# A change to a kernel

A Trainium2 kernel in raw Bass. Each change is traced through the code before it is run; then its result is given, and at the end why.

## The inputs

From the reference program:

~~~python
kernel_name = 'mk_flamingo_gated_d1_seqx_r4_0e9701'
~~~

The reference program's inputs, by name, type and shape:

~~~text
x: float32 [8, 256, 256]
ctx_1024: float32 [8, 256, 256]
mask_BxSxS2_ik1: int32 [8, 256, 256]
g_xattn: float32 [1]
g_ffn: float32 [1]
L0_xattn_Wq: float32 [256, 256]
L0_xattn_bq: float32 [256]
L0_xattn_Wk: float32 [256, 256]
L0_xattn_bk: float32 [256]
L0_xattn_Wv: float32 [256, 256]
L0_xattn_bv: float32 [256]
L0_xattn_ln_gamma: float32 [256]
L0_xattn_ln_beta: float32 [256]
L0_ffn_wqkv: float32 [2, 256, 1536]
L0_ffn_q_scale: float32 [2, 64]
L0_ffn_k_scale: float32 [2, 64]
L0_ffn_wo: float32 [2, 512, 256]
L0_ffn_ln_g: float32 [2, 256]
L0_ffn_ln_b: float32 [2, 256]
L0_ffn_w1: float32 [2, 256, 1364]
L0_ffn_b1: float32 [2, 1364]
L0_ffn_w2: float32 [2, 682, 256]
L0_ffn_b2: float32 [2, 256]
~~~

## The kernel

This version passes the check below. Parts that the changes do not touch are left out, as marked.

~~~python
from contextlib import ExitStack
import concourse.bass as bass
from concourse import mybir
P = 128
F32 = mybir.dt.float32
F32R = mybir.dt.float32r
I32 = mybir.dt.int32
ALU = mybir.AluOpType
ACT = mybir.ActivationFunctionType
AX = mybir.AxisListType
NEG = -1.0e30
LN_EPS = 1e-5
L2_EPS2 = 1e-24
HEADS, DH = 8, 64
QK_SCALE = 8.0
FMAX_DMA = 16
def wait(eng, semaphore, value):
    if isinstance(value, int) and value <= 0:
# ... lines 19 to 21 left out
    for semaphore, value in waits:
        wait(eng, semaphore, value)
    eng.sem_inc(passed, 1)
def build(nc, x, ctx_in, mask, g_xattn, g_ffn, Wq, bq, Wk, bk, Wv, bv, ln_gamma, ln_beta,
          wqkv, q_scale, k_scale, wo, ln_g, ln_b, w1, b1, w2, b2, rot_tab, win_mask, ident_in, shift_in, out):
    NB, S, D = x.shape
    T = S // P
    KC = D // P
    DEPTH = wqkv.shape[0]
    INNER = HEADS * DH
    PAIRS = HEADS // 2
    HID = w2.shape[1]
    HC = (HID + P - 1) // P
    HT = HID - (HC - 1) * P
    hrows = [P] * (HC - 1) + [HT]
    HF = HID - HT
    GT = P // 2
    W1C = 2 * HF + GT + HT
    STEPS = DEPTH * NB
    XSCALE = float(D) ** -0.5
    YTC = S + 3
# ... lines 43 to 48 stand in the diff
        def sb(name, shape, dt=F32):
            return st.enter_context(nc.sbuf_tensor(name, shape, dt))
        def sem(name):
            return st.enter_context(nc.semaphore(name))
        wqkv_hl = [sb(f"wqkv_{n}", [P, KC, 3 * INNER], F32R) for n in ("hi", "lo")]
        wo_hl = [sb(f"wo_{n}", [P, PAIRS, D], F32R) for n in ("hi", "lo")]
        w1_hl = [sb(f"w1_{n}", [P, KC, W1C], F32R) for n in ("hi", "lo")]
        w2_hl = [sb(f"w2_{n}", [P, HC, D], F32R) for n in ("hi", "lo")]
        ident = sb("ident", [P, P])
        shift = sb("shift", [P, 2 * P])
        wmask = sb("wmask", [P, 3 * P])
        rtab = sb("rtab", [P, T, 2, 2 * DH])
        qks = sb("qks", [P, DEPTH, 2 * DH])
        tc_sb = [sb(f"tc_sb{l}", [P, T, 2, DH]) for l in range(DEPTH)]
        ts_sb = [sb(f"ts_sb{l}", [P, T, 2, DH]) for l in range(DEPTH)]
        bqk = sb("bqk", [P, 2, KC])
# ... lines 65 to 67 left out
        b2_bc = [sb(f"b2_bc{l}", [P, D]) for l in range(DEPTH)]
        lgb = sb("lgb", [P, DEPTH, 2, KC])
        b1_sb = sb("b1_sb", [P, DEPTH, 2, HC])
# ... lines 71 to 78 left out
        wq_sb, wk_sb, wv_sb = (arena[:, XTILES + i, :].rearrange("p (k d) -> p k d", k=KC) for i in range(3))
# ... lines 80 to 82 left out
        for c in (KC * 3 * INNER, PAIRS * D, KC * W1C, HC * D):
# ... lines 84 to 86 left out
        wqkv_raw, wo_raw, w1_raw, w2_raw = (
            raw[:, cols[i]:cols[i + 1]].rearrange("p (k n) -> p k n", k=k)
            for i, k in enumerate((KC, PAIRS, KC, HC)))
# ... lines 90 to 95 left out
        yT = [sb(f"yT_{n}", [P, KC * YTC], F32R) for n in ("hi", "lo")]
# ... lines 97 to 108 left out
        mn, ls, rl = (sb(n, [P, HEADS, T]) for n in ("mn", "ls", "rl"))
        oT = [sb(f"oT_{n}", [P, PAIRS, S], F32R) for n in ("hi", "lo")]
        x1 = sb("x1", [P, T, D])
        hst = sb("hst", [P, T, 2, 6])
        hmv = sb("hmv", [P, T, 2])
        hrs = sb("hrs", [P, T])
        hmr = sb("hmr", [P, T])
        table_touch = sb("table_touch", [P, 2])
        hn = sb("hn", [P, T, D])
        hT = [sb(f"hT_{n}", [P, KC, S], F32R) for n in ("hi", "lo")]
        gl = sb("gl", [P, 2, S])
        u_pair = sb("u_pair", [P, 2, S])
# ... lines 121 to 126 stand in the diff
            return ps[:, i, :]
        def halves(i):
            return ps[:, i, :].rearrange("p (t n) -> p t n", t=2)
        ident_loaded, wx_in, cst_in, rot_in, cst2_in, wa_in, wb_in, wc_in = (
            sem(n) for n in ("ident_loaded", "wx_in", "cst_in", "rot_in", "cst2_in", "wa_in", "wb_in", "wc_in"))
        wa_high, wb_high, wc_high = sem("wa_high"), sem("wb_high"), sem("wc_high")
        wa_low, wb_low, wc_low = sem("wa_low"), sem("wb_low"), sem("wc_low")
# ... lines 134 to 139 stand in the diff
        dve_passed, pool_passed = sem("dve_passed"), sem("pool_passed")
        x_loaded, c_loaded, m_loaded, xres_loaded = (
            sem(n) for n in ("x_loaded", "c_loaded", "m_loaded", "xres_loaded"))
        xmid_stored, y_stored = sem("xmid_stored"), sem("y_stored")
        stats, var, eps_add, rstd_done = (
            [sem(f"{n}_{k}") for k in ("x", "ctx", "mid")] for n in ("stats", "var", "eps", "rstd"))
        (xn_done, c_tr, xn_tr, cT_done, xnT_done, k_mm, q_mm, v_mm, kT_x, qT_x,
         v_x, s_mm, mb_done, smax, nbx, exp_x, rlx, p_tr, pT_x, ctx_mm, xc_done, tn_done, tg_done,
         xmid_done, xrb_done, y_done_x) = (sem(n) for n in (
             "xn_done", "c_tr", "xn_tr", "cT_done", "xnT_done", "k_mm", "q_mm",
             "v_mm", "kT_x", "qT_x", "v_x", "s_mm", "mb_done", "smax", "nbx", "exp_x", "rlx", "p_tr",
             "pT_x", "ctx_mm", "xc_done", "tn_done", "tg_done", "xmid_done", "xrb_done", "y_done_x"))
        ynext_in, yres_in, xm_in, res_stored = (
            sem(n) for n in ("ynext_in", "yres_in", "xm_in", "res_stored"))
        (y_tr, sh_mm, yT_high, yT_done, qk_mm, v_mm2, sq_done, ss_done, ssc_done, rn_done, rot_done, sum_done, ksum_done,
         ks_done, v_done, o_high, hT_high, u_raw, u_high, qk_tr, q_done, k_done, s_mm2, mn_done, e_done, rl_done,
         pn_done, pt_tr, pT_done, pv_mm, o_done, wo_mm, x1_done, hbn_a, hbn, heps, hrstd, hneg_done, hshift_done, hn_done, h_tr,
         hT_done, up_mm, gl_done, u_done, xb_done, dn_mm, yo_done, res_done) = (sem(n) for n in (
# ... lines 158 to 160 left out
             "mn_done", "e_done", "rl_done", "pn_done", "pt_tr", "pT_done", "pv_mm", "o_done",
             "wo_mm", "x1_done", "hbn_a", "hbn", "heps", "hrstd", "hneg_done", "hshift_done", "hn_done", "h_tr", "hT_done", "up_mm",
             "gl_done", "u_done", "xb_done", "dn_mm", "yo_done", "res_done"))
        block = st.enter_context(nc.Block())
        def rows(ap):
            return ap.rearrange("(t p) d -> p t d", p=P)
        def flat(t):
            return t[:].rearrange("p t d -> p (t d)")
        def run_x(eng, turn, between=lambda b: None):
            for b in range(NB + 2):
                turn(b, b < NB, 1 <= b <= NB, b >= 2, b < NB - 1)
                if b <= NB:
# ... lines 173 to 178 stand in the diff
                        arena[:, 0:8, :].rearrange("p (k i) n -> p k (i n)", k=KC)[:, :, 0:W1C],
                        pT[:].rearrange("p a n -> p (a n)")[:, 0:HC * D].rearrange("p (k n) -> p k n", k=HC)]
            return [wqkv_raw, wo_raw, w1_raw, w2_raw]
        def pieces(l, part):
            full = raws(l)
            if part == "wa":
                found = []
                for j in range(3):
                    c = slice(j * INNER, (j + 1) * INNER)
                    found.append((full[0][:, :, c], wqkv_hl[0][:, :, c], wqkv_hl[1][:, :, c]))
                return found + [(full[1], wo_hl[0][:], wo_hl[1][:])]
            if part == "wb":
                return [(full[2][:, k, :], w1_hl[0][:, k, :], w1_hl[1][:, k, :]) for k in range(KC)]
            return [(full[3][0:r, c, :], w2_hl[0][0:r, c, :], w2_hl[1][0:r, c, :])
                    for c, r in ((slice(0, HC - 1), P), (slice(HC - 1, HC), HT))]
# ... lines 194 to 205 left out
        def _(sp):
# ... lines 207 to 226 left out
            for l in range(DEPTH):
# ... lines 228 to 230 left out
            for l in range(DEPTH):
                small += [(b2_bc[l][:], b2[l, :].partition_broadcast(P)),
                          (lgb[:, l, 0, :], ln_g[l, :].rearrange("(k p) -> p k", p=P)),
                          (lgb[:, l, 1, :], ln_b[l, :].rearrange("(k p) -> p k", p=P))]
                for half in range(2):
                    o = half * HID
                    q = half * GT
                    small += [(b1_sb[:, l, half, 0:HC - 1],
                               b1[l, o:o + HID - HT].rearrange("(c p) -> p c", p=P)),
                              (b1_sb[q:q + HT, l, half, HC - 1:HC],
                               b1[l, o + HID - HT:o + HID].unsqueeze(1))]
            assert 16 * len(small[12:]) == CONSTS
            for dst, src in small[:7]:
                sp.dma_start(dst, src, allow_slow_non_contiguous=True).then_inc(cst_in, 16)
            def load_layer(l, part):
# ... lines 246 to 250 left out
                elif part == 2:
                    w1_of = w1[l].rearrange("(k p) n -> p k n", p=P)
                    for to, of, n in ((0, 0, HF), (HF, HID, HF), (2 * HF, HF, GT), (2 * HF + GT, HID + HF, HT)):
                        sp.dma_start(w1_to[:, :, to:to + n], w1_of[:, :, of:of + n]).then_inc(wb_in, 16)
                else:
                    sp.dma_start(w2_to[:, 0:HC - 1, :],
                                 w2[l, 0:HID - HT, :].rearrange("(c p) n -> p c n", p=P)).then_inc(wc_in, 16)
                    sp.dma_start(w2_to[0:HT, HC - 1, :], w2[l, HID - HT:HID, :]).then_inc(wc_in, 16)
            def load_constants(which):
                for dst, src in which:
                    sp.dma_start(dst, src, allow_slow_non_contiguous=True).then_inc(cst2_in, 16)
            def turn(b, project, weigh, finish, ahead):
# ... lines 263 to 286 left out
                if b == 1:
                    load_layer(0, 1)
                    for dst, src in small[7:12]:
                        sp.dma_start(dst, src, allow_slow_non_contiguous=True).then_inc(rot_in, 16)
# ... lines 291 to 295 left out
            def load_residual(n):
                wait(sp, xmid_done, n)
                sp.dma_start(x_res, rows(x[n])).then_inc(xres_loaded, 16)
            def store_y(n):
                sp.dma_start(ystream[n], arena[:, 7 if n == NB - 1 else 16, :]).then_inc(y_stored, 16)
            def store_mid(n):
                sp.wait_ge(xmid_done, n + 1)
                sp.dma_start(xmid[n], arena[:, 15, :]).then_inc(xmid_stored, 16)
            def first_input():
                sp.wait_ge(y_stored, 16)
                sp.dma_start(flat(y_next), ystream[0]).then_inc(ynext_in, 16)
            sp.wait_ge(xn_done, T)
# ... lines 308 to 313 stand in the diff
                    sp.wait_ge(ctx_mm, NB)
                    load_layer(1, 2)
                if isinstance(s, int) and s == 1:
                    sp.wait_ge(y_done_x, T * (NB - 1))
                    store_y(NB - 2)
                    store_mid(NB - 1)
                    sp.wait_ge(y_last_done, T)
                    store_y(NB - 1)
                    sp.wait_ge(xmid_stored, 16 * NB)
                    sp.wait_ge(y_stored, 16 * NB)
                    sp.wait_ge(wb_low, KC)
                    for part in (0, 1, 3):
                        load_layer(1, part)
                if la is not None:
                    wait(sp, x1_done, s)
                    sp.dma_start(flat(y_res), ystream[s]).then_inc(yres_in, 16)
                    if not (isinstance(s, int) and s == STEPS - 1):
                        wait(sp, y_tr, s + 1)
                        if la == 0:
                            wait(sp, res_stored, 16 * f)
                        else:
# ... lines 335 to 340 stand in the diff
                    sp.wait_ge(res_done, f)
                    sp.dma_start(arena[:, XTILES + 2, :], xmid[f - NB]).then_inc(xm_in, 16)
                if lf is not None:
                    sp.wait_ge(res_done, s)
                    sp.dma_start(rows(out[f - NB]) if lf else ystream[f + NB].rearrange("p (t d) -> p t d", t=T),
                                 yo).then_inc(res_stored, 16)
            run_steps(sp, step)
            sp.wait_ge(res_stored, 16 * STEPS)
        @block.tensor
        def _(pe):
            mm = nc.tensor.matmul
            def transpose_rows(src, b):
                for k in range(KC):
                    for t in range(T):
                        last = nc.tensor.transpose(bank(b)[:, k * S + t * P:k * S + t * P + P],
                                                   src[:, t, k * P:(k + 1) * P], ident[:])
                return last
            def split_product(out, lhsT, rhs, start, stop):
                for i, (a, b) in enumerate(((0, 0), (0, 1), (1, 0))):
                    last = mm(out, lhsT(a), rhs(b), start=(start and i == 0), stop=(stop and i == 2))
                return last
            pe.wait_ge(ident_loaded, 16)
            def project_T(w, src, b, done):
                for m in range(KC):
                    for k in range(KC):
                        last = mm(bank(b)[:, m * S:(m + 1) * S], w[:, k, m * P:(m + 1) * P],
                                  src[:, k, :], start=(k == 0), stop=(k == KC - 1))
                last.then_inc(done, 1)
            def score(b):
                pe.wait_ge(kT_x, KC * (b + 1))
                pe.wait_ge(qT_x, KC * (b + 1))
                wait(pe, smax, T * b)
                for qt in range(T):
                    for k in range(KC):
                        last = mm(bank(5)[:, qt * S:(qt + 1) * S], xqT[:, k, qt * P:(qt + 1) * P],
                                  xkT[:, k, :], start=(k == 0), stop=(k == KC - 1))
                last.then_inc(s_mm, 1)
            def transpose_probs(b):
                pe.wait_ge(exp_x, T * (b + 1))
                wait(pe, pT_x, b)
                for kt in range(T):
                    for qt in range(T):
                        last = nc.tensor.transpose(bank(6)[:, kt * S + qt * P:kt * S + qt * P + P],
                                                   xp[:, qt, kt * P:(kt + 1) * P], ident[:])
                last.then_inc(p_tr, 1)
            def weigh_values(b):
# ... lines 387 to 389 left out
                for qt in range(T):
                    for kt in range(T):
                        last = mm(bank(7)[:, qt * D:(qt + 1) * D], xpT[:, kt, qt * P:(qt + 1) * P],
                                  xv[:, kt, :], start=(kt == 0), stop=(kt == T - 1))
                last.then_inc(ctx_mm, 1)
            def turn(b, project, weigh, finish, ahead):
# ... lines 396 to 406 left out
                if project:
                    if isinstance(b, int) and b == 0:
                        pe.wait_ge(wx_in, 48)
                    pe.wait_ge(cT_done, b + 1)
                    wait(pe, kT_x, KC * b)
                    project_T(wk_sb, cT, 2, k_mm)
                    wait(pe, v_x, b)
                    for t in range(T):
                        for k in range(KC):
                            last = mm(bank(4)[:, t * D:(t + 1) * D], cT[:, k, t * P:(t + 1) * P],
                                      wv_sb[:, k, :], start=(k == 0), stop=(k == KC - 1))
                    last.then_inc(v_mm, 1)
                if weigh:
                    transpose_probs(b - 1)
                if project:
                    pe.wait_ge(xnT_done, b + 1)
                    wait(pe, qT_x, KC * b)
# ... lines 424 to 429 left out
            pe.wait_ge(cT_done, NB)
            transpose_rows(y_next, 0).then_inc(y_tr, 1)
            def up_parts(c):
                if c < HC - 1:
                    return [(c * P, P, 0), (HF + c * P, P, 1)]
                return [(2 * HF, GT + HT, 0)]
            def bias_products(l):
                pe.wait_ge(wb_in, 16 * WB_PARTS * (l + 1))
                if l:
                    pe.wait_ge(v_done, T)
                else:
# ... lines 441 to 452 stand in the diff
                def project(t, parts):
                    i = 0 if t == 0 else 3
                    if t == 0 and 0 in parts:
                        pe.wait_ge(yT_done, s + 1)
                        if isinstance(s, int) and s == 0:
                            pe.wait_ge(xnT_done, NB)
                            pe.wait_ge(kT_x, KC * NB)
                            pe.wait_ge(qT_x, KC * NB)
                            pe.wait_ge(v_x, NB)
                    elif 0 in parts:
                        wait(pe, pT_done, HEADS * s)
                    for j in parts:
# ... lines 465 to 469 left out
                        if t == 0 and isinstance(s, int) and s in (0, NB):
                            pe.wait_ge(wa_low, FIRST * la + j + 1)
                        o = bank(i + j) if j < 2 else bank(2 + 4 * t)
                        for k in range(KC):
                            c0 = k * YTC - k + t * P
                            last = split_product(o, lambda a: yT[a][:, c0:c0 + P],
                                                 lambda a: wqkv_hl[a][:, k, j * INNER:(j + 1) * INNER],
                                                 k == 0, k == KC - 1)
                        last.then_inc((qk_mm, qk_mm, v_mm2)[j], 1)
                def up(c):
                    i = 5 + c % 2
                    if c == 0:
                        pe.wait_ge(hT_done, s)
                        if lf == 1 or (isinstance(s, int) and s == 1):
                            pe.wait_ge(wb_low, KC * (lf + 1))
# ... lines 485 to 492 left out
                    for o, r, n in up_parts(c):
                        for k in range(KC):
                            last = split_product(ps[0:r, i, n * S:(n + 1) * S],
                                                 lambda a: w1_hl[a][:, k, o:o + r], lambda a: hT[a][:, k, :],
                                                 k == 0, k == KC - 1)
                    last.then_inc(up_mm, 1)
                def tr_heads(t, j):
# ... lines 500 to 504 left out
                    for c in range(PAIRS):
                        last = nc.tensor.transpose(bank(i + j)[:, c * P:(c + 1) * P],
                                                   t1[:, t, j * INNER + c * P:j * INNER + (c + 1) * P],
                                                   ident[:])
                    last.then_inc(qk_tr, 1)
                def scores_own(pair):
                    for h in (2 * pair, 2 * pair + 1):
                        if h >= SB:
                            pe.wait_ge(mn_done, T * (HEADS * s + h - SB + 1))
                    for h in (2 * pair, 2 * pair + 1):
                        r = slice(h % 2 * DH, h % 2 * DH + DH)
                        mm(bank(h % SB)[:, 0:P], qT[r, pair, 0:P], kT[r, pair, 0:P], start=True, stop=True)
                def scores_both(pair):
                    for h in (2 * pair, 2 * pair + 1):
                        r = slice(h % 2 * DH, h % 2 * DH + DH)
                        mm(bank(h % SB)[:, P:3 * P], qT[r, pair, P:S], kT[r, pair, :], start=True, stop=True)\
                            .then_inc(s_mm2, 1)
                def tr_probs(h):
                    b, p = bank(3 + h % 2), pr[:, h % NS, :]
                    pe.wait_ge(pn_done, T * (HEADS * s + h + 1))
                    if h >= 2:
                        pe.wait_ge(pT_done, HEADS * s + h - 1)
                    nc.tensor.transpose(b[:, 0:P], p[:, 2 * P:3 * P], ident[:])
                    nc.tensor.transpose(b[:, P:2 * P], p[:, 0:P], ident[:])
                    nc.tensor.transpose(b[:, 2 * P:3 * P], p[:, P:2 * P], ident[:]).then_inc(pt_tr, 1)
                def weighted(pair):
                    b = bank(5 + pair % 2)
                    pe.wait_ge(pT_done, HEADS * s + 2 * pair + 2)
                    if pair >= 2:
# ... lines 534 to 539 stand in the diff
                           start=True, stop=False)
                    for j in range(2):
                        h = 2 * pair + j
                        mm(b[j * DH:(j + 1) * DH, P:S], vs[:, 1, h * DH:(h + 1) * DH], pT[:, h % 4, 0:P],
                           start=False, stop=True).then_inc(pv_mm, 1)
                def down(n):
                    t, c = n // HC, n % HC
                    if t == 0:
                        pe.wait_ge(u_done, HC * f + c + 1)
                    o = bank(7)[:, t * D:(t + 1) * D]
                    if c < HC - 1:
                        last = split_product(o, lambda a: u[a][:, c, t * P:(t + 1) * P],
                                             lambda a: w2_hl[a][:, c, :], c == 0, False)
                    else:
                        for a in range(2):
                            last = mm(o, u[0][:, c, t * P:(t + 1) * P], w2_hl[a][:, c, :], start=False, stop=(a == 1))
                    if n == T * HC - 1:
                        last.then_inc(dn_mm, 1)
                def shift_rows():
                    pe.wait_ge(x1_done, s)
                    wait(pe, res_done, f)
                    o = bank(7)[:, 0:T * P].rearrange("p (t n) -> p t n", t=T)
                    mm(o[:, 0, :], shift[:, 0:P], x1[:, 0, P:D], start=True, stop=True)
                    mm(o[:, 1, :], shift[:, 0:P], x1[:, 1, P:D], start=True, stop=False)
                    mm(o[:, 1, :], shift[:, P:2 * P], x1[:, 0, P:D], start=False, stop=True).then_inc(sh_mm, 1)
                A, F = la is not None, lf is not None
                first = isinstance(s, int) and s == 0
# ... lines 567 to 613 left out
                if A:
# ... lines 615 to 634 left out
                    if not (isinstance(s, int) and s == STEPS - 1):
# ... lines 636 to 640 left out
                if A:
                    pe.wait_ge(mn_done, T * HEADS * (s + 1))
                    if isinstance(s, int) and s in (0, NB):
                        pe.wait_ge(wa_low, FIRST * (la + 1))
                    for t in range(T):
                        for c in range(PAIRS):
                            if t == 0:
                                pe.wait_ge(o_done, PAIRS * s + c + 1)
                            last = split_product(bank(2)[:, t * D:(t + 1) * D],
                                                 lambda a: oT[a][:, c, t * P:(t + 1) * P],
                                                 lambda a: wo_hl[a][:, c, :], c == 0, c == PAIRS - 1)
                    last.then_inc(wo_mm, 1)
            run_steps(pe, step)
        @block.scalar
        def _(act):
            A = nc.scalar.activation
            def high_part(l, part, i):
# ... lines 658 to 666 left out
                if part == "wb":
                    act.wait_ge(w1_scaled, KC * l + i + 1)
# ... lines 669 to 671 left out
                A(high, full, ACT.Copy).then_inc(made, 1)
                if part == "wc" and i == 1:
                    A(w2_hl[0][GT:GT + HT, HC - 1, :], full, ACT.Copy).then_inc(w2_copied, 1)
            def turn(b, project, weigh, finish, ahead):
                def projected(i):
# ... lines 677 to 679 left out
                    if isinstance(b, int) and b == 0:
                        act.wait_ge(cst_in, 16 * 7)
                    for m in range(KC):
                        A(dst[:, m, :], halves(2 + i)[:, m, :], ACT.Identity,
                          bias=bqk[:, j, m:m + 1]).then_inc(done, 1)
                if project:
                    act.wait_ge(c_tr, b + 1)
                    wait(act, v_mm, b)
                    A(cT, halves(0), ACT.Copy).then_inc(cT_done, 1)
                    act.wait_ge(xn_tr, b + 1)
                    wait(act, q_mm, b)
                    A(xnT, halves(1), ACT.Copy).then_inc(xnT_done, 1)
# ... lines 692 to 702 left out
                if weigh:
                    act.wait_ge(p_tr, b)
                    wait(act, ctx_mm, b - 1)
                    A(xpT, halves(6), ACT.Copy).then_inc(pT_x, 1)
# ... lines 707 to 727 left out
            def evac_yT(n):
                act.wait_ge(y_tr, n)
                dst = yT[0][:].rearrange("p (k c) -> p k c", c=YTC)[:, :, 0:S]
                A(dst, halves(0), ACT.Copy).then_inc(yT_high, 1)
# ... lines 732 to 740 left out
            def step(s, la, lf):
                f = s - 1
                def squares(t, j):
# ... lines 744 to 746 left out
                    A(sqb[:, j * INNER:(j + 1) * INNER], bank(i + j), ACT.Square).then_inc(sq_done, 1)
                def values(t):
                    act.wait_ge(v_mm2, T * s + t + 1)
                    wait(act, pv_mm, HEADS * s)
                    A(vs[:, t, :], bank(2 + 4 * t), ACT.Copy).then_inc(v_done, 1)
                def gelu(c):
                    act.wait_ge(up_mm, HC * f + c + 1)
                    wait(act, u_raw, HC * f + max(0, c - 1))
                    r = hrows[c]
                    if c < HC - 1:
                        A(gl[:, c % 2, :], ps[:, 5 + c % 2, S:2 * S], ACT.Gelu,
                          bias=b1_sb[:, lf, 1, c:c + 1]).then_inc(gl_done, 1)
# ... lines 759 to 764 stand in the diff
                    A(u[0][0:r, c, :], u_full[c % 4][0:r, :], ACT.Copy).then_inc(u_high, 1)
                def queries_T():
                    act.wait_ge(qk_tr, 2 * T * s + 1)
                    wait(act, s_mm2, HEADS * s)
                    A(qT[:, :, 0:P], bank(0).rearrange("p (c n) -> p c n", c=PAIRS), ACT.Copy).then_inc(q_done, 1)
                def keys_T(t):
                    i = 0 if t == 0 else 3
                    act.wait_ge(qk_tr, 2 * (T * s + t) + 2)
                    A(kT[:, :, t * P:(t + 1) * P], bank(i + 1).rearrange("p (c n) -> p c n", c=PAIRS),
                      ACT.Copy).then_inc(k_done, 1)
                def exps(h):
# ... lines 776 to 779 left out
                    for t, (a, b) in enumerate(((0, P), (P, 3 * P))):
                        A(pr[:, h % NS, a:b], sm[:, h % NS, a:b], ACT.Exp, bias=mn[:, h, t:t + 1],
                          scale=-1.0, accum_out=ls[:, h, t:t + 1]).then_inc(e_done, 1)
                def probs_T(h):
                    act.wait_ge(pt_tr, HEADS * s + h + 1)
                    wait(act, pv_mm, HEADS * s + (h - 2 if h % 2 == 0 else h - 3) if h >= 4 else HEADS * s)
                    A(pT[:, h % 4, :], bank(3 + h % 2)[:, 0:3 * P], ACT.Copy).then_inc(pT_done, 1)
                def heads_out(pair):
                    act.wait_ge(pv_mm, HEADS * s + 2 * pair + 2)
                    wait(act, wo_mm, s)
                    A(oT[0][:, pair, :], bank(5 + pair % 2)[:, 0:S], ACT.Copy).then_inc(o_high, 1)
                def normalise_rows():
# ... lines 792 to 795 left out
                    for t in range(T):
                        for i, half in enumerate((x1[:, t, 0:P], bank(7)[:, t * P:(t + 1) * P])):
                            last = A(hn[:, t, i * P:(i + 1) * P], half, ACT.Identity,
                                     bias=hmr[:, t:t + 1], scale=hrs[:, t:t + 1])
                    last.then_inc(hn_done, 1)
                if la is not None:
                    squares(0, 0)
                    squares(0, 1)
                    squares(1, 0)
                if lf is not None:
                    normalise_rows()
                if la is not None:
                    squares(1, 1)
                    values(0)
                if lf is not None:
                    act.wait_ge(h_tr, s)
                    wait(act, up_mm, HC * f)
                    A(hT[0][:], halves(7), ACT.Copy).then_inc(hT_high, 1)
# ... lines 814 to 819 stand in the diff
                    high_u(0)
                if la is not None:
                    queries_T()
                if lf is not None:
# ... lines 824 to 829 stand in the diff
                    high_u(2)
                    gelu(4)
                    high_u(3)
                if la is not None:
                    keys_T(1)
                if lf is not None:
                    high_u(4)
                    gelu(5)
                if isinstance(s, int) and s == NB:
                    high_part(1, "wa", FIRST - 1)
                if isinstance(s, int) and s == 0:
                    high_part(0, "wb", 0)
                    high_part(0, "wb", 1)
                if la is not None:
# ... lines 844 to 852 left out
                    if not (isinstance(s, int) and s == STEPS - 1):
                        evac_yT(s + 2)
                    heads_out(PAIRS - 1)
                if isinstance(s, int) and s == 0:
                    normalise_mid(NB - 2)
                if isinstance(s, int) and s == NB - 1:
                    for i in range(FIRST - 1):
                        high_part(1, "wa", i)
                if isinstance(s, int) and s == NB:
                    for part in ("wb", "wc"):
                        for i in range(KC):
# ... lines 864 to 866 left out
        def _(dve):
            V = nc.vector
            V.memset(nhalf[:], -0.5).then_inc(nhalf_set, 1)
            V.memset(table_touch[:], 0.0).then_inc(touch_set, 1)
            def statistics(kind, n, values):
                for t in range(T):
                    V.bn_stats(xst[:, kind, t, :], values[:, t, :]).then_inc(stats[kind], 1)
                for t in range(T):
                    wait_apart(dve, dve_passed, (stats[kind], T * n + t + 1))
                    V.bn_aggr(xmv[:, kind, t, :], xst[:, kind, t, :]).then_inc(var[kind], 1)
            def context(b):
# ... lines 878 to 880 left out
                for t in range(T):
                    V.scalar_tensor_tensor(xc[:, t, :], halves(7)[:, t, :], xmv[:, 1, t, 0:1], gam_bc[:],
                                           ALU.subtract, ALU.mult).then_inc(xc_done, 1)
            def add_context(b):
# ... lines 885 to 889 left out
                for t in range(T):
                    last = V.scalar_tensor_tensor(x_mid[:, t, :], xc[:, t, :], xrs[:, 1, t:t + 1],
                                                  x_res[:, t, :], ALU.mult, ALU.add)
                last.then_inc(xmid_done, 1)
# ... lines 894 to 901 left out
            def turn(b, project, weigh, finish, ahead):
                if not weigh and finish:
                    return
                if weigh:
                    wait(dve, ctx_mm, b - 1)
                    dve.wait_ge(v_mm, b)
                    V.tensor_tensor(xv, halves(4), bv_bc[:].unsqueeze(1).to_broadcast([P, T, D]),
                                    ALU.add).then_inc(v_x, 1)
                if weigh:
                    wait_apart(dve, dve_passed, (s_mm, b), (mb_done, b),
                               (exp_x, T * (b - 1)))
                    for t in range(T):
                        V.tensor_tensor_reduce(xs[:, t, :], halves(5)[:, t, :], mbias[:, t, :], 1.0, NEG,
                                               ALU.add, ALU.max, xmx[:, t:t + 1]).then_inc(smax, 1)
                    dve.wait_ge(smax, T * b)
                    V.tensor_scalar(xnb[:], xmx[:], -XSCALE, None, ALU.mult).then_inc(nbx, 1)
                if project:
                    dve.wait_ge(m_loaded, 16 * (b + 1))
                    wait(dve, smax, T * b)
                    V.tensor_scalar(mbias, m_in, 0, NEG, ALU.is_equal, ALU.mult).then_inc(mb_done, 1)
                if ahead:
                    input_statistics(b + 1)
                if finish:
                    context(b - 2)
                if finish and b < NB:
                    add_context(b - 2)
                    mid_statistics(b - 2)
            def low_part(l, part, i):
                made, ready, n = {"wa": (wa_high, wa_low, FIRST), "wb": (wb_high, wb_low, KC)}[part]
                wait(dve, ready, n * l + i)
                full, high, low = pieces(l, part)[i]
# ... lines 933 to 945 stand in the diff
                V.tensor_tensor(lo, halves(0), hi.bitcast(F32), ALU.subtract).then_inc(yT_done, 1)
            def between(b):
                if b == 2:
                    dve.wait_ge(tanh_done, 1)
                    V.tensor_scalar(gam_bc[:], gam_bc[:], tg[:, 0:1], None, ALU.mult).then_inc(prep_done, 1)
                    V.tensor_scalar(bet_bc[:], bet_bc[:], tg[:, 0:1], None, ALU.mult).then_inc(prep_done, 1)
                    dve.wait_ge(prep_done, 2)
                if b == NB:
                    dve.wait_ge(zeros_set, ZEROS)
                    low_yT(1)
            input_statistics(0)
            dve.wait_ge(cst_in, 16 * 7)
            run_x(dve, turn, between)
            H = DH // 2
            dve.wait_ge(prep_done, 2 + 3 * DEPTH)
            def step(s, la, lf):
                f = s - 1
                def norms(t, j):
                    dve.wait_ge(sq_done, 2 * (T * s + t) + j + 1)
                    wait(dve, rn_done, T * (s - 1) + t + 1 if not isinstance(s, int) or s else 0)
                    V.tensor_reduce(ss[:, t, j * HEADS:(j + 1) * HEADS],
                                    sqb[:, j * INNER:(j + 1) * INNER].rearrange("p (h d) -> p h d", d=DH),
                                    AX.X, ALU.add).then_inc(ss_done, 1)
                def turned_parts(t):
                    i = 0 if t == 0 else 3
                    qk = ps[:, i:i + 2, :].rearrange("p a (h d) -> p a h d", d=DH)
                    return (qk, *(b.rearrange("p (a h d) -> p a h d", a=2, d=DH) for b in (t1[:, t, :], t2)))
                def rotate_cos(t):
                    wait(dve, qk_tr, 2 * (T * (s - 1) + t + 1) if not isinstance(s, int) or s else 0)
                    qk, a1, _ = turned_parts(t)
                    tc = tc_sb[la][:, t].unsqueeze(2).to_broadcast([P, 2, HEADS, DH])
                    V.tensor_tensor(a1, qk, tc, ALU.mult)
                def rotate_sin(t):
# ... lines 979 to 981 left out
                    ts = ts_sb[la][:, t].unsqueeze(2).to_broadcast([P, 2, HEADS, DH])
                    V.tensor_tensor(a2[:, :, :, 0:H], qk[:, :, :, H:DH], ts[:, :, :, 0:H], ALU.mult)
                    V.tensor_tensor(a2[:, :, :, H:DH], qk[:, :, :, 0:H], ts[:, :, :, H:DH], ALU.mult)\
                        .then_inc(rot_done, 1)
                def add_queries(t):
                    dve.wait_ge(rot_done, T * s + t + 1)
                    V.tensor_tensor(t1[:, t, 0:INNER], t1[:, t, 0:INNER], t2[:, 0:INNER],
                                    ALU.add).then_inc(sum_done, 1)
                def add_both(t):
                    dve.wait_ge(rot_done, T * s + t + 1)
                    V.tensor_tensor(t1[:, t, :], t1[:, t, :], t2, ALU.add).then_inc(sum_done, 1)
                def scale_heads(t):
# ... lines 994 to 998 left out
                    by = rn[:, t, :].unsqueeze(2).to_broadcast([P, 2 * HEADS, DH])
                    V.tensor_tensor(heads, heads, by, ALU.mult).then_inc(ks_done, 1)
                def low_hT():
                    dve.wait_ge(hT_high, s)
                    V.tensor_tensor(hT[1][:], halves(7), hT[0][:].bitcast(F32), ALU.subtract).then_inc(hT_done, 1)
                def gated(c):
# ... lines 1005 to 1009 left out
                    V.scalar_tensor_tensor(u_full[c % 4][0:r, :], ps[0:r, 5 + c % 2, 0:S],
                                           b1_sb[0:r, lf, 0, c:c + 1], gl[0:r, c % 2, :],
                                           ALU.add, ALU.mult).then_inc(u_raw, 1)
                def high_last_u():
                    c, r = HC - 1, hrows[HC - 1]
                    dve.wait_ge(u_raw, HC * s)
                    V.tensor_copy(u[0][0:r, c, :], u_full[c % 4][0:r, :]).then_inc(u_last, 1)
                def low_oT(pair):
                    dve.wait_ge(o_high, PAIRS * s + pair + 1)
                    V.tensor_tensor(oT[1][:, pair, :], bank(5 + pair % 2)[:, 0:S],
                                    oT[0][:, pair, :].bitcast(F32), ALU.subtract).then_inc(o_done, 1)
                def row_min(h):
                    wait_apart(dve, dve_passed, (s_mm2, HEADS * s + h + 1),
                               (e_done, T * (HEADS * s + max(0, h - NS + 1))))
                    for t, (a, b) in enumerate(((0, P), (P, 3 * P))):
                        V.tensor_tensor_reduce(sm[:, h % NS, a:b], bank(h % SB)[:, a:b], wmask[:, a:b], 1.0,
                                               -NEG, ALU.add, ALU.min, mn[:, h, t:t + 1]).then_inc(mn_done, 1)
                def row_sum(h):
                    dve.wait_ge(e_done, T * (HEADS * s + h + 1))
                    wait(dve, pn_done, T * HEADS * s)
                    V.reciprocal(rl[:, h, :], ls[:, h, :]).then_inc(rl_done, 1)
                A, F = la is not None, lf is not None
                def shifted_halves(t):
                    return (x1[:, t, 0:P], bank(7)[:, t * P:(t + 1) * P])
                def row_statistics():
                    dve.wait_ge(sh_mm, s)
                    for t in range(T):
                        for i, half in enumerate(shifted_halves(t)):
                            V.bn_stats(hst[:, t, i, :], half).then_inc(hbn_a, 1)
                    wait(dve, heps, f)
                    wait(dve, hneg_done, f)
                    for t in range(T):
                        wait_apart(dve, dve_passed, (hbn_a, 2 * (T * f + t + 1)))
                        V.bn_aggr(hmv[:, t, :], hst[:, t, :, :]).then_inc(hbn, 1)
                def queries_T():
                    dve.wait_ge(qk_tr, 2 * (T * s + 1) + 1)
                    wait(dve, s_mm2, HEADS * s)
                    V.tensor_copy(qT[:, :, P:S], bank(3).rearrange("p (c n) -> p c n", c=PAIRS)).then_inc(q1_done, 1)
                def add_down():
# ... lines 1049 to 1051 left out
                    V.tensor_tensor(yo, halves(7), x1b, ALU.add).then_inc(yo_done if lf else res_done, 1)
                    if lf == 1:
                        dve.wait_ge(yo_done, s - NB)
                        dve.wait_ge(xm_in, 16 * (s - NB))
                        V.scalar_tensor_tensor(yo, yo, tg[:, 1:2], xm_res,
                                               ALU.mult, ALU.add).then_inc(res_done, 1)
                start = isinstance(s, int) and s == 0
# ... lines 1059 to 1084 left out
                if F:
                    gated(2)
                if A:
                    scale_heads(1)
                if F:
                    gated(3)
                if F:
                    gated(4)
                if A:
                    queries_T()
                if F:
                    gated(5)
# ... lines 1097 to 1104 stand in the diff
                    row_sum(0)
                    row_min(2)
                    for h in range(HEADS):
                        if h + 1 < HEADS:
                            row_sum(h + 1)
                        if start and h in (2, 4):
                            low_part(0, "wb", h // 2 - 1)
                        if h + 3 < HEADS:
                            row_min(h + 3)
                        if start and h == 3:
                            add_context(NB - 2)
                        if start and h == 5:
                            mid_statistics(NB - 2)
                        if h >= 4 and h % 2 == 0:
                            low_oT((h - 4) // 2)
# ... lines 1120 to 1125 stand in the diff
                    low_oT(PAIRS - 1)
                    if not (isinstance(s, int) and s == STEPS - 1):
                        low_yT(s + 2)
                    if isinstance(s, int) and s == NB - 1:
                        low_part(1, "wa", 0)
                    if isinstance(s, int) and s == NB:
                        low_part(1, "wb", 0)
                    if start:
                        add_context(NB - 1)
                        mid_statistics(NB - 1)
                if A:
                    dve.wait_ge(wo_mm, s + 1)
# ... lines 1138 to 1140 left out
                    V.tensor_tensor(x1[:], halves(2), y_res[:], ALU.add).then_inc(x1_done, 1)
                if isinstance(s, int) and s == NB - 1:
                    low_part(1, "wa", 2)
                if isinstance(s, int) and s == NB:
# ... lines 1145 to 1147 left out
        def _(pool):
            G = nc.gpsimd
            pool.wait_ge(nhalf_set, 1)
            def rstd(var, dst, a, b, after_a):
                G.tensor_scalar(dst, var, LN_EPS, 1.0, ALU.add, ALU.mult).then_inc(a, 1)
                pool.wait_ge(a, after_a)
                G.tensor_tensor(dst, dst, nhalf[:, 0:T], ALU.pow).then_inc(b, 1)
            def rstd_x(kind, n):
                wait_apart(pool, pool_passed, (var[kind], T * (n + 1)))
                rstd(xmv[:, kind, :, 1], xrs[:, kind, :], eps_add[kind], rstd_done[kind], n + 1)
# ... lines 1158 to 1182 left out
            def add_beta(b):
                pool.wait_ge(xres_loaded, 16 * (b + 1))
                G.tensor_tensor(x_res, x_res, bet_bc[:].unsqueeze(1).to_broadcast([P, T, D]),
                                ALU.add).then_inc(xrb_done, 1)
            def context_rstd(b):
                wait_apart(pool, pool_passed, (var[1], T * (b + 1)), (xle_done, b + 1), (xmid_done, b))
                G.tensor_tensor(xrs[:, 1, :], xmv[:, 1, :, 1], xl2[:], ALU.add).then_inc(eps_add[1], 1)
# ... lines 1190 to 1212 left out
            def turning_tables(l):
                pool.wait_ge(rot_in, 16 * 5)
                H = DH // 2
                sc = qks[:, l, :].rearrange("p (a d) -> p a d", a=2).unsqueeze(1).to_broadcast([P, T, 2, DH])
# ... lines 1217 to 1231 left out
            def step(s, la, lf):
# ... lines 1233 to 1240 left out
                def add_keys(t):
                    pool.wait_ge(rot_done, T * s + t + 1)
                    G.tensor_tensor(t1[:, t, INNER:2 * INNER], t1[:, t, INNER:2 * INNER], t2[:, INNER:2 * INNER],
                                    ALU.add).then_inc(ksum_done, 1)
                def low_u(c):
# ... lines 1246 to 1251 left out
                    low = u[1][0:r, c, :] if c < HC - 1 else u[0][GT:GT + r, c, :]
                    G.tensor_tensor(low, u_full[c % 4][0:r, :], u[0][0:r, c, :].bitcast(F32),
                                    ALU.subtract).then_inc(u_done, 1)
                def scale_w1(l):
                    wait_apart(pool, pool_passed, (b1_mm, l + 1))
                    w1_in = raws(l)[2]
                    for k in range(KC):
                        G.tensor_scalar(w1_in[:, k, :], w1_in[:, k, :], lgb[:, l, 0, k:k + 1], 1.0,
                                        ALU.mult, ALU.mult).then_inc(w1_scaled, 1)
                def normalise(h):
                    wait_apart(pool, pool_passed, (rl_done, HEADS * s + h + 1))
                    for t, (a, b) in enumerate(((0, P), (P, 3 * P))):
# ... lines 1264 to 1273 left out
                start = isinstance(s, int) and s == 0
# ... lines 1275 to 1280 left out
                def add_offset():
                    pool.wait_ge(x1_done, s)
                    wait(pool, res_done, f)
                    G.tensor_tensor(x1b, x1[:], b2_bc[lf][:].unsqueeze(1).to_broadcast([P, T, D]),
                                    ALU.add).then_inc(xb_done, 1)
# ... lines 1286 to 1303 left out
                if isinstance(s, int) and s == 1:
                    scale_w1(1)
                if isinstance(s, int) and s == NB - 1:
                    low_part(1, "wa", 1)
                if isinstance(s, int) and s == NB:
# ... lines 1309 to 1315 left out
def host_tables(S):
    import numpy as np
    half = np.arange(0, DH, 2, dtype=np.float32)
    inv = (np.float32(1.0) / np.float32(10000.0) ** (half / np.float32(DH))).astype(np.float32)
    t = np.arange(S, dtype=np.float32)
    fr = t[:, None] * inv[None, :]
    base = (half + np.float32(0.4 * DH)) / np.float32(1.4 * DH)
# ... lines 1323 to 1340 left out
def kernel(**inputs):
# ... lines 1342 to 1348 left out
    args = [nc.dram_tensor(n, a.shape, mybir.dt.from_np(a.dtype), kind="ExternalInput").ap()
            for n, a in arrays.items()]
    out = nc.dram_tensor("out", arrays['x'].shape, F32, kind="ExternalOutput").ap()
# ... lines 1352 to 1354 left out
~~~

## The check

Each version is built for the chip and then run in the instruction-level simulator with its race detector on. The run must end, and the outputs must be finite and agree with the reference within bounds. A version can fail by a data race, a semaphore race, a deadlock, NaN or inf, wrong values, a read of memory that it has not written, or a refusal by the build. The simulator fills memory that was never written with NaN and refuses most reads of bytes that still belong to an earlier tile.

## Change 1, to the kernel above

~~~diff
--- before.py
+++ after.py
@@ -43,6 +43,7 @@
     NS, SB = 4, 3
     assert S == 2 * P and D == 2 * P and DEPTH == 2
     xmid = nc.dram_tensor("xmid", [NB, P, T * D], F32, kind="Internal").ap()
+    offsets = nc.dram_tensor("offsets", [DEPTH, 4 * ((W1C + 3) // 4)], F32, kind="Internal").ap()
     ystream = nc.dram_tensor("ystream", [STEPS, P, T * D], F32, kind="Internal").ap()
     st = ExitStack()
     with st:
@@ -121,6 +122,8 @@
         hn_flat = hn[:].rearrange("p t d -> p (t d)")
         u_full = [u_pair[:, 0, :], u_pair[:, 1, :], hn_flat[:, 0:S], hn_flat[:, S:2 * S]]
         u = [sb(f"u_{n}", [P, HC, S], F32R) for n in ("hi", "lo")]
+        offset_row = [t[:].rearrange("p a n -> p (a n)") for t in (gl, u_pair)]
+        offset_col = sb("offset_col", [P, DEPTH, 2, HC])
         assert W1C <= 3 * T * D and HC * D <= 4 * 3 * P
         ps = st.enter_context(nc.psum_tensor("ps", [P, 8, 512], F32))
         def bank(i):
@@ -134,6 +137,7 @@
         x_neg, x_shift, xle_done = sem("x_neg"), sem("x_shift"), sem("xle_done")
         mid_neg, mid_shift, y_last_done = sem("mid_neg"), sem("mid_shift"), sem("y_last_done")
         w2_copied = sem("w2_copied")
+        row_out, row_stored, col_in = sem("row_out"), sem("row_stored"), sem("col_in")
         b1_mm, b1_done, w1_scaled = sem("b1_mm"), sem("b1_done"), sem("w1_scaled")
         zeros_set, nhalf_set, tanh_done, prep_done = sem("zeros_set"), sem("nhalf_set"), sem("tanh_done"), sem("prep_done")
         touch_set, q1_done, u_last = sem("touch_set"), sem("q1_done"), sem("u_last")
@@ -173,6 +177,8 @@
                     between(b + 1)
         FIRST = 4
         b1_bank = (5, 6)
+        RP = (W1C + 3) // 4
+        row_parts = [(i * RP, min(RP, W1C - i * RP)) for i in range(4)]
         def raws(l):
             if l == 0:
                 return [turned[:].rearrange("p (k n) -> p k n", k=KC), kT[:],
@@ -308,6 +314,20 @@
             load_x(1)
             run_x(sp, turn)
             sp.wait_ge(y_stored, 16 * (NB - 2))
+            def turn_offsets(l):
+                sp.wait_ge(row_out, l + 1)
+                for i in range(4):
+                    sp.dma_start(offsets[l, i * RP:(i + 1) * RP].unsqueeze(0),
+                                 offset_row[l][32 * i:32 * i + 1, 0:RP]).then_inc(row_stored, 16)
+                sp.wait_ge(row_stored, 64 * (l + 1))
+                for half in range(2):
+                    sp.dma_start(offset_col[:, l, half, 0:HC - 1],
+                                 offsets[l, half * HF:(half + 1) * HF].rearrange("(c p) -> p c", p=P),
+                                 allow_slow_non_contiguous=True).then_inc(col_in, 16)
+                    o = 2 * HF + half * GT
+                    sp.dma_start(offset_col[half * GT:half * GT + HT, l, half, HC - 1:HC],
+                                 offsets[l, o:o + HT].unsqueeze(1),
+                                 allow_slow_non_contiguous=True).then_inc(col_in, 16)
             def step(s, la, lf):
                 f = s - 1
                 if isinstance(s, int) and s == 0:
@@ -335,6 +355,8 @@
                             sp.wait_ge(res_stored, 16 * (s + 2 - NB))
                         sp.dma_start(flat(y_next), ystream[s + 1]).then_inc(ynext_in, 16)
                 if isinstance(s, int) and s == 0:
+                    for l in range(DEPTH):
+                        turn_offsets(l)
                     store_mid(NB - 2)
                     load_residual(NB - 1)
                 if lf == 1:
@@ -441,12 +463,10 @@
                     pe.wait_ge(cst2_in, CONSTS)
                     pe.wait_ge(smax, T * NB)
                 w1_in = raws(l)[2]
-                for c in range(HC):
-                    for o, r, n in up_parts(c):
-                        for k in range(KC):
-                            last = mm(ps[0:r, b1_bank[l], n * HC + c:n * HC + c + 1],
-                                      w1_in[:, k, o:o + r], lgb[:, l, 1, k:k + 1],
-                                      start=(k == 0), stop=(k == KC - 1))
+                for k in range(KC):
+                    for i, (o, n) in enumerate(row_parts):
+                        last = mm(ps[32 * i:32 * i + 1, b1_bank[l], 0:n], lgb[:, l, 1, k:k + 1],
+                                  w1_in[:, k, o:o + n], start=(k == 0), stop=(k == KC - 1))
                 last.then_inc(b1_mm, 1)
             def step(s, la, lf):
                 f = s - 1
@@ -534,6 +554,8 @@
                         pe.wait_ge(o_done, PAIRS * s + pair - 1)
                     elif lf is not None:
                         pe.wait_ge(u_done, HC * s)
+                    else:
+                        pe.wait_ge(row_out, pair + 1)
                     for j in range(2):
                         h = 2 * pair + j
                         mm(b[j * DH:(j + 1) * DH, 0:S], vs[:, 0, h * DH:(h + 1) * DH], pT[:, h % 4, P:3 * P],
@@ -759,6 +781,9 @@
                     else:
                         A(gl[0:r, c % 2, :], ps[GT:GT + r, 5 + c % 2, 0:S], ACT.Gelu,
                           bias=b1_sb[GT:GT + r, lf, 1, c:c + 1]).then_inc(gl_done, 1)
+                def offsets_out(l):
+                    act.wait_ge(b1_mm, l + 1)
+                    A(offset_row[l][:, 0:RP], bank(b1_bank[l])[:, 0:RP], ACT.Copy).then_inc(row_out, 1)
                 def high_u(c):
                     act.wait_ge(u_raw, HC * f + c + 1)
                     r = hrows[c]
@@ -814,6 +839,8 @@
                     A(table_touch[:, 1:2], table_touch[:, 0:1], ACT.Gelu)
                 if la is not None:
                     values(1)
+                if isinstance(s, int) and s == 0:
+                    offsets_out(0)
                 if lf is not None:
                     gelu(0)
                     gelu(1)
@@ -824,6 +851,8 @@
                     gelu(2)
                 if la is not None:
                     keys_T(0)
+                if isinstance(s, int) and s == 0:
+                    offsets_out(1)
                 if lf is not None:
                     high_u(1)
                     gelu(3)
@@ -933,13 +962,12 @@
                 dve.wait_ge(made, n * l + i + 1)
                 V.tensor_tensor(low, full, high.bitcast(F32), ALU.subtract).then_inc(ready, 1)
             def fold_offset(l):
-                dve.wait_ge(b1_mm, l + 1)
-                sums = ps[:, b1_bank[l], 0:2 * HC].rearrange("p (h c) -> p h c", h=2)
-                V.tensor_tensor(b1_sb[:, l, :, 0:HC - 1], b1_sb[:, l, :, 0:HC - 1], sums[:, :, 0:HC - 1],
+                dve.wait_ge(col_in, 64 * (l + 1))
+                V.tensor_tensor(b1_sb[:, l, :, 0:HC - 1], b1_sb[:, l, :, 0:HC - 1], offset_col[:, l, :, 0:HC - 1],
                                 ALU.add).then_inc(b1_done, 1)
                 for half, q in enumerate((0, GT)):
                     b = b1_sb[q:q + HT, l, half, HC - 1:HC]
-                    V.tensor_tensor(b, b, sums[q:q + HT, 0, HC - 1:HC], ALU.add).then_inc(b1_done, 1)
+                    V.tensor_tensor(b, b, offset_col[q:q + HT, l, half, HC - 1:HC], ALU.add).then_inc(b1_done, 1)
             def low_yT(n):
                 dve.wait_ge(yT_high, n)
                 hi, lo = (p[:].rearrange("p (k c) -> p k c", c=YTC)[:, :, 0:S] for p in yT)
@@ -1097,8 +1125,6 @@
                     high_last_u()
                 if start:
                     dve.wait_ge(cst2_in, CONSTS)
-                    fold_offset(0)
-                    fold_offset(1)
                 if A:
                     row_min(0)
                     row_min(1)
@@ -1120,6 +1146,9 @@
                     if start:
                         context(NB - 1)
                     low_oT(PAIRS - 2)
+                    if start:
+                        fold_offset(0)
+                        fold_offset(1)
                 if F:
                     add_down()
                 if A:
~~~

### Trace

**Step 1. The hunks in order.**
- DRAM scratch `offsets` [2, 4·RP].
- `offset_row` aliases `gl` and `u_pair`; new SBUF tile `offset_col` [P, 2, 2, HC].
- Semaphores `row_out`, `row_stored`, `col_in`.
- `RP`, `row_parts`: W1C is cut in four.
- SP: `turn_offsets(l)` stores four rows, then loads four column pieces. It is called for l = 0, 1 in step 0, before `store_mid(NB - 2)`.
- PE: `bias_products` makes rows at partitions 0, 32, 64, 96 of bank 5 or 6.
- PE: `weighted` waits on `row_out` when there is no F part and pair < 2.
- ACT: `offsets_out(0)` comes after `values(1)`, and `offsets_out(1)` after `keys_T(0)`.
- DVE: `fold_offset` reads `offset_col`, waits on `col_in`, and moves to after `low_oT(PAIRS - 2)`.

**Step 2. Are the new matmuls legal and right?** `lgb[:, l, 1, k:k + 1]` is a stationary operand of one column, and `w1_in[:, k, o:o + n]` is the moving one. `gated(5)` is the last call, so HC = 6 and HF = 640. With HT at most 64, W1C is at most 1408 and RP at most 352, which fits one bank of 512 fp32. Outputs start at 0, 32, 64 and 96, which are the four column tiles. The k loop is outside and four groups are open at once in one bank. The Trainium skill (PSUM) states that the clearing done by a first matmul covers the bank in the written quadrants only, and each group has its own quadrant. `start=(k == 0)` therefore clears no other group's sum. The product is the same sum over k, transposed.

**Step 3. Do the indices come back to the right places?** Row piece i goes to `offsets[l, i * RP:(i + 1) * RP]`, so element o of DRAM is w1 column o. Columns 0 to HF−1 are half 0 and HF to 2·HF−1 half 1, as `load_layer` places them. `"(c p) -> p c"` gives partition p, chunk c, as for `b1_sb`. The tails start at 2·HF and 2·HF + GT with HT elements and land at partitions 0 and 64, column HC−1. Both match `b1_sb[q:q + HT, l, half, HC - 1:HC]`. Inputs of the tail add all start at partition q, so no quadrants are mixed.

**Step 4. Does the copy read unwritten PSUM?** `A(offset_row[l][:, 0:RP], bank(b1_bank[l])[:, 0:RP], ACT.Copy)` reads 128 partitions, while the products wrote four. Bank 5 was filled by `score`: T·S = 512 columns on all partitions. Bank 6 was filled by `transpose_probs` and again by the t = 1 values product (`bank(2 + 4 * t)`). The other rows are stale but written, and only rows 0, 32, 64, 96 are stored. The last piece may be shorter than RP, but those trailing columns are never loaded back.

**Step 5. Is a bank overwritten while it is read?** Bank 5 takes the layer 0 rows after `pe.wait_ge(smax, T * NB)`. Bank 6 takes layer 1 after `pe.wait_ge(v_done, T)`, so `values(1)` has read it. The next writers in step 0 are `weighted(0)` on bank 5 and `weighted(1)` on bank 6. These wait for `row_out` 1 and 2 through `pe.wait_ge(row_out, pair + 1)`. Pairs 2 and 3 follow on `o_done`. Both banks are covered.

**Step 6. Are `gl` and `u_pair` still being read by the stores when step 1 writes them?** The stores are waited by `sp.wait_ge(row_stored, 64 * (l + 1))`, the column loads follow, and DVE waits for `col_in` 128 before its later `x1_done` of step 0. Step 1's F work starts from `x1_done`. With 128 all eight loads are in, so the reads are over.

**Step 7. Is there a cycle?** ACT waits for `b1_mm` 2 before `keys_T(1)`. `bias_products(1)` needs `wb_in`, loaded by SP at the head of step 0, and `v_done` T, which `values(1)` has given earlier on ACT. The place of the PE call is in lines left out; no printed line puts it behind `scores_both`. SP's wait for `row_out` 2 precedes `store_mid(NB - 2)` and `load_residual(NB - 1)`. `row_out` depends on neither of these, and DVE needs the residual only in `add_context(NB - 1)`, after the folds. No printed cycle appears.

**Step 8. Are the counts on the new DMA semaphores sound?** `row_stored`: layer 0 issues four increments of 16, and SP waits for 64 before issuing anything more. Layer 1 issues four more and waits for 128. Each wait equals everything issued so far, so it can be met in one way only.

`col_in`: layer 0 issues four loads, a total of 64. SP does not wait for them. It goes to `turn_offsets(1)`, waits for `row_out` 2, issues four row stores, waits for `row_stored` 128, and issues four more loads on `col_in`. DVE does `dve.wait_ge(col_in, 64 * (l + 1))` with l = 0, that is 64, while up to 128 may arrive.

Can layer 1's increments help meet 64? That needs an order between the completion of layer 0's loads, or DVE's wait for 64, and the issue of layer 1's loads. `row_out` 2 comes from ACT and PE, neither of which waits on `col_in`. `row_stored` counts the stores, not the loads. The only waiter on `col_in` is `fold_offset`, and nothing SP waits for before layer 1's loads comes after it. DVE reaches the fold only after `low_oT(PAIRS - 2)`, so all eight loads may already be issued.

Could the shared SP queue order them? The Trainium skill (DMA: Bandwidth & Descriptors) says completion is not FIFO per issuing engine, that two in-flight DMAs sharing a semaphore can let a wait pass before the earlier one has landed, and that an intermediate value does not tell which bytes are in. The shapes differ too: the main loads have 128 partitions, the tails HT partitions, so they use different numbers of engines. Say layer 0's half 1 tail is late: 48 plus 16 from a layer 1 load gives 64, and `fold_offset(0)` reads `offset_col[q:q + HT, 0, 1, HC - 1:HC]` before it lands. The wait has no unique set of increments. The finding stands.

**Step 9. Remaining places.** `fold_offset(1)` waits for 128, which is everything issued. `b1_done` still counts three per layer. `offset_col` adds 2·2·6·4 = 96 bytes a partition; the total cannot be formed from the printed lines. `dve.wait_ge(cst2_in, CONSTS)` stays, so the `b1_sb` contents are loaded before the fold.

**Step 10. Weighing.** Arithmetic, banks, buffers and layout close. One thing does not: the wait for `col_in` 64 can be met by a mixture of layer 0 and layer 1 loads. In a likely timing the layer 0 loads land long before, so values would come out right, but a race detector judges the missing order. An accompanying data race on `offset_col` has the same cause. The forecast is a report of a semaphore race on `col_in`; the main doubt is whether the detector treats loads on one queue as ordered.

Verdict before the run: it fails with a semaphore race (chance of passing: 24 in 100).

### Result

The version failed with a semaphore race.

~~~text
SemaphoreRace: DVE (I-5002) waits for semaphore $123 col_in >= 64, which can be met by SP (I-196) (incremented it to 16), SP (I-197) (incremented it to 32), SP (I-198) (incremented it to 48), SP (I-199) (incremented it to 64) and also by SP (I-206) (incremented it to 80), SP (I-207) (incremented it to 96), SP (I-208) (incremented it to 112), SP (I-209) (incremented it to 128): on hardware the wait may pass after either.
~~~

## Trying a fix

Step 8 found this fault: SP I-196 to I-199 are layer 0's four loads, I-206 to I-209 layer 1's, and DVE I-5002 is `fold_offset(0)` waiting for 64 of 128. The wait must count all eight loads; both folds run together, so nothing earlier is needed.

~~~diff
--- before.py
+++ after.py
@@ -963,5 +963,5 @@
                 V.tensor_tensor(low, full, high.bitcast(F32), ALU.subtract).then_inc(ready, 1)
             def fold_offset(l):
-                dve.wait_ge(col_in, 64 * (l + 1))
+                dve.wait_ge(col_in, 64 * DEPTH)
                 V.tensor_tensor(b1_sb[:, l, :, 0:HC - 1], b1_sb[:, l, :, 0:HC - 1], offset_col[:, l, :, 0:HC - 1],
                                 ALU.add).then_inc(b1_done, 1)
~~~

Eight loads raise `col_in` by 16 each, so 128 is met only when all have landed, and no partial count is waited for. `fold_offset(1)` already needed 128, so the patch adds no new dependency and no space. `row_stored` is waited for at everything issued. The remaining risk is a fault hidden behind the first: DVE no longer waits for `b1_mm` early in step 0, and left-out lines may have relied on that. Chance of passing: 82 in 100.

The patched version passed the check.

The run confirms that the wait for the full total cures the race; it was not run on a chip. "The wait must count all eight loads" is too strong: an SP wait for `col_in` 64 before layer 1's loads would also do. "adds no new dependency" is false for `fold_offset(0)`, which now waits for layer 1's loads too and gives up that overlap. The fear about left-out lines did not come true in the check.

## Why change 1 failed

The Trainium skill (DMA: Bandwidth & Descriptors) gives the rule: with two DMAs in flight on one semaphore, a wait can pass on the later one's increments. Before the change `fold_offset` waited on `b1_mm`, raised by PE matmuls, which complete in program order. On a chip a lagging layer 0 load could leave `fold_offset(0)` adding a piece not landed.

The trace in hindsight. Step 8 decided it, and its example of 48 plus 16 agrees with the message. Step 6's reliance on 128 holds, since 128 is the full total.

Step 7's verdict on a cycle rested on printed lines only, the place of the `bias_products` calls being left out; the patched version's pass settles in the simulator that there is no deadlock. That pass also bears out steps 2 to 5 there.

Step 10's doubt is settled for this wait: the detector did not take these loads on one queue as ordered. The message names the semaphore race only; the data race on `offset_col` that step 10 expected beside it was not reported, and the patched version passes without one.

To carry over. When a change issues two groups of DMAs on one semaphore, check whether the engine that issues the second knows by then that the first has landed; if not, of the waits on that semaphore only one for the total of both says that the first has landed, unless each group gets its own semaphore.
